# A change to a kernel

A Trainium2 kernel in raw Bass. Each change is traced through the code before it is run; then its result is given, and at the end why.

## The inputs

From the reference program:

~~~python
kernel_name = 'mk_hybrid_d1_jaxref_r8_bd9ab5'
~~~

The reference program's inputs, by name, type and shape:

~~~text
L0_attn_a_x: float32 [4, 1024, 256]
L0_attn_a_lora_start_indices: int32 [4]
L0_attn_a_Wq: float32 [256, 256]
L0_attn_a_Aq: float32 [4, 16, 256]
L0_attn_a_Bq: float32 [4, 256, 16]
L0_attn_a_Wk: float32 [256, 256]
L0_attn_a_Ak: float32 [4, 16, 256]
L0_attn_a_Bk: float32 [4, 256, 16]
L0_attn_a_Wv: float32 [256, 256]
L0_attn_a_Av: float32 [4, 16, 256]
L0_attn_a_Bv: float32 [4, 256, 16]
L0_attn_a_Wo: float32 [256, 256]
L0_attn_a_Ao: float32 [4, 16, 256]
L0_attn_a_Bo: float32 [4, 256, 16]
L0_attn_b_w_in: float32 [256, 1288]
L0_attn_b_conv_w: float32 [768, 4]
L0_attn_b_conv_b: float32 [768]
L0_attn_b_dt_bias: float32 [8]
L0_attn_b_A_log: float32 [8]
L0_attn_b_D: float32 [8]
L0_attn_b_norm_w: float32 [512]
L0_attn_b_w_out: float32 [512, 256]
L0_ffn_Wr: float32 [256, 4]
L0_ffn_br: float32 [4]
L0_ffn_Wg: float32 [4, 256, 1024]
L0_ffn_Wu: float32 [4, 256, 1024]
L0_ffn_Wd: float32 [4, 1024, 256]
~~~

## The kernel

This version passes the check below. Parts that the changes do not touch are left out, as marked.

~~~python
from contextlib import ExitStack
import numpy as np
import concourse.bass as bass
from concourse import mybir
F32 = mybir.dt.float32
F32R = mybir.dt.float32r
BF16 = mybir.dt.bfloat16
I32 = mybir.dt.int32
U32 = mybir.dt.uint32
ALU = mybir.AluOpType
ACT = mybir.ActivationFunctionType
AX = mybir.AxisListType.X
P = 128
BATCH, SEQ, D = 4, 1024, 256
DT = D // P
T = SEQ // P
NT = BATCH * T
HEADS, DH = 16, 16
GROUP = 4
GROUPS = HEADS // GROUP
ADAPTERS, RANK = 4, 16
EXPERTS, FF = 4, 1024
SLOTS = NT + EXPERTS - 1
# ... lines 24 to 28 left out
class Semaphores:
    def __init__(self, nc, ctx):
        self.nc, self.ctx, self.held = nc, ctx, {}
    def __call__(self, name):
        if name not in self.held:
            self.held[name] = self.ctx.enter_context(self.nc.semaphore(name))
# ... lines 35 to 43 left out
    def __init__(self, eng, sem, base=0):
        self.eng, self.sem, self.base, self.n = eng, sem, base, 0
# ... lines 46 to 53 left out
    step(nc.vector.memset(var_eps, 0.0), wait=False)
# ... lines 55 to 59 left out
def attention(nc, X, C, A):
# ... lines 61 to 65 left out
    HEAD_BANKS = 3
    STEPS = [(c, j) for c in range(2) for j in range(HALF * (c + 1))]
    NS = len(STEPS)
    CORE = 2 * NS
# ... lines 70 to 123 left out
    for U in range(UNITS):
# ... lines 125 to 141 left out
    with ExitStack() as held, ExitStack() as ctx:
        sems = Semaphores(nc, held)
        def sb(name, shape, dt=F32):
            return ctx.enter_context(nc.sbuf_tensor("a_" + name, shape, dt))
        def sem(name):
            return sems("a_" + name)
        ps_e = ctx.enter_context(nc.psum_tensor("a_ps_e", [P, HEAD_BANKS, 512], F32))
        ps_m = ctx.enter_context(nc.psum_tensor("a_ps_m", [P, BANKS, 512], F32))
        ps_a = ctx.enter_context(nc.psum_tensor("a_ps_a", [P, 512], F32))
# ... lines 151 to 173 left out
        x_t = sb("x_t", [P, DT, SEQ])
        raw = sb("raw", [P, 4, 512])
        swapped = sb("swapped", [P, 2, 512])
        high = sb("high", [P, 2, 512])
        low = sb("low", [P, 2, 512])
        q_st = sb("q_st", [P, BUFS, SEQ], F32R)
        k_st = sb("k_st", [P, BUFS, SEQ], F32R)
        vals = sb("vals", [P, 2, T, (HEADS + 1) * 17])
        peak = sb("peak", [P, 2, 2, T, 2])
# ... lines 183 to 188 stand in the diff
        w_in, b_in, x_in, tables_in = sem("w_in"), sem("b_in"), [sem(f"x_in{b}") for b in range(BATCH)], sem("tables_in")
        rope_in = sem("rope_in")
# ... lines 191 to 197 left out
        rotated, high_ready, low_ready = sem("rotated"), sem("high_ready"), sem("low_ready")
        scr_out = [sem(f"scr_out{i}") for i in range(2)]
        pair_in = [C["sems"](f"rows_pair{i}") for i in range(BUFS)]
        rows_in = [C["sems"](f"rows_top{i}") for i in range(BUFS)]
# ... lines 202 to 205 left out
        out_in = [sem(f"out_in{c}") for c in range(2)]
        sums_in = [sem(f"sums_in{c}") for c in range(2)]
# ... lines 208 to 215 stand in the diff
            x = A["x"]
            for m, name in enumerate("qkvo"):
                sp.dma_start(w_nat[:, m], A["W" + name].rearrange("(t p) d -> p t d", p=P)).then_inc(w_in, 16)
            for half in range(2):
                sp.dma_start(X[:, half * HALF:(half + 1) * HALF], x[:, half * HALF:(half + 1) * HALF]
# ... lines 221 to 226 left out
            for n in range(2):
                for par in range(2):
                    for half in range(2):
                        sp.dma_start(scr[n][par, :, 2, :, half * 512:(half + 1) * 512],
                                     high[:, n]).then_inc(scr_filled, 16)
            def swap(blk, i):
                sp.wait_ge(piece_act, ACT_NO["qk", blk, i] + 1)
                if blk >= 1 or i >= 2:
# ... lines 235 to 247 stand in the diff
                sp.dma_start(sums_d[(U // 2) % 2, c, U % 2], acc[16:P:32, c]).then_inc(sums_out[c], 16)
                if b >= 1 and g < 2:
                    sp.wait_ge(piece_ps, PIECE_NO["out", b - 1, 3] + 1)
                for u in range(GROUP):
# ... lines 252 to 257 stand in the diff
                if B >= 1:
                    sp.wait_ge(inverse_out[c], 16 * B)
# ... lines 260 to 270 left out
                             ).then_inc(den_in[c], 16)
# ... lines 272 to 284 stand in the diff
                for n in range(CORE):
# ... lines 286 to 292 left out
                        spread_inverse(U // 2 - 1, 1)
# ... lines 294 to 304 stand in the diff
                        store_inverse(U // 2, 0)
# ... lines 306 to 308 left out
            gather_sums(UNITS - 1, 1)
# ... lines 310 to 315 stand in the diff
            step(nc.vector.memset(causal[:, 0:512 - P], 0.0))
# ... lines 317 to 327 left out
            def moments(b):
                for t in range(b * T, (b + 1) * T):
                    step(nc.vector.bn_stats(stats[:, t], X[:, t]), wait=t + 1 == (b + 1) * T)
# ... lines 331 to 350 left out
            def add_out(b, i):
                e = "out", b, i
                dve.wait_ge(piece_ps, PIECE_NO[e] + 1)
                to = X[:, b * T + 2 * i:b * T + 2 * i + 2]
# ... lines 355 to 433 left out
        def _(pool):
# ... lines 435 to 445 left out
            def rotate(blk, i, part):
                half = slice(i // 2 * 512, i // 2 * 512 + 512)
                base = (4 * (blk - 1) + i) * 2
                if part == 0:
                    pool.wait_ge(swap_in[i], 32 * (blk + 1))
                    nc.gpsimd.tensor_tensor(raw[:, i], raw[:, i], rope[:, 0, half], ALU.mult).then_inc(pool_step, 1)
                elif part == 1:
                    nc.gpsimd.tensor_tensor(swapped[:, i % 2], swapped[:, i % 2], rope[:, 1, half], ALU.mult
                                            ).then_inc(pool_step, 1)
                else:
                    pool.wait_ge(pool_step, base + 2)
# ... lines 457 to 463 stand in the diff
                    pool.wait_ge(scr_out[k], 96 * (blk + 1))
                if p == 0:
                    pool.wait_ge(scr_filled, 16 * 8)
                if p >= BUFS:
                    pool.wait_ge(shifted_ps, ((p - BUFS) // 2 + 1) * 2 * CORE)
                for n, to in enumerate((q_st, k_st)):
# ... lines 470 to 485 left out
            def scale(B, c):
                pool.wait_ge(den_in[c], 16 * (B + 1))
                pool.wait_ge(out_in[c], 64 * (2 * B + 2))
# ... lines 489 to 494 stand in the diff
                select(0, m)
# ... lines 496 to 513 left out
            ROPE_AT = {6: (0, 0), 7: (0, 1), 8: (0, 2), 9: (1, 0), 10: (1, 1), 11: (1, 2), 12: (2, 0), 13: (2, 1),
                       14: (2, 2), 15: (0, 3), 17: (1, 3), 19: (3, 0), 21: (3, 1), 23: (3, 2)}
            for U in range(UNITS):
                b, g = U // GROUPS, U % GROUPS
                more = b + 1 < BATCH
                for n in range(CORE):
                    if DIAG[n // 2]:
                        mask(U, n)
                    if g % 2 == 1 and more and n in ROPE_AT:
                        i, part = ROPE_AT[n]
                        if part < 3:
                            rotate(2 * b + 2 + g // 2, i, part)
                        else:
# ... lines 527 to 532 stand in the diff
                        load(2 * (U + 2))
                    for p in MAX_AT.get(U * CORE + n - 1, []):
# ... lines 535 to 545 left out
        def _(act):
            def evacuate(e):
# ... lines 548 to 554 left out
                elif what == "qk":
                    if k >= 1:
                        act.wait_ge(low_ready, 4 * (k - 1) + i + 1)
                    nc.scalar.copy(raw[:, i], bank).then_inc(piece_act, 1)
                elif what == "v":
                    if k >= 2 and i == 0:
                        act.wait_ge(pv_done, (k - 1) * GROUPS * NS)
                    if k == 0 and i == 0:
                        act.wait_ge(ones_ready, 1)
                    to = vals[:, k % 2, 2 * i:2 * i + 2].rearrange("p t (h c) -> p t h c", c=17)[:, :, 0:HEADS, 0:DH]
                    nc.scalar.copy(to, bank.rearrange("p (t h d) -> p t h d", t=2, h=HEADS)).then_inc(piece_act, 1)
                else:
                    if k >= 2:
                        act.wait_ge(rows_in[(k - 2) % BUFS], 32 * ((k - 2) // BUFS + 1))
                    nc.scalar.copy(less_t[:, k % 2], bank[0:2 * T, 0:P]).then_inc(piece_act, 1)
            def round_high(blk, i):
                act.wait_ge(rotated, 4 * blk + i + 1)
                if blk == 0 and i == 0:
# ... lines 573 to 579 stand in the diff
                    act.wait_ge(sums_out[c], 16 * U)
                    act.wait_ge(out_in[c], 64 * U)
                nc.scalar.copy(acc[:, c], ps_a[:]).then_inc(acc_sb, 1)
            def exponential(U, n):
                N = U * CORE + n
                if N >= RING:
                    act.wait_ge(pv_done, (N - RING) // 2 + 1)
                q0 = begin(n // 2)
                for r in range(2):
# ... lines 589 to 594 stand in the diff
                act.dma_start(a_cat[:, m], A["A" + name].rearrange("e r d -> (e r) d")).then_inc(tables_in, 16)
            for m in range(4):
                act.wait_ge(wt_ps, m + 1)
                nc.scalar.copy(w_t[:, m], ps_e[:, m % HEAD_BANKS, :].rearrange("p (t d) -> p t d", t=DT)).then_inc(wt_sb, 1)
            act.dma_start(rope[:], A["rope"]).then_inc(rope_in, 16)
            for m in range(4):
                act.wait_ge(wt_ps, 5 + m)
                nc.scalar.copy(b_t[:, m], ps_e[0:64, (4 + m) % HEAD_BANKS, 0:D]).then_inc(wt_sb, 1)
# ... lines 603 to 608 left out
            for k in range(CUTS[0]):
                if k in AMID:
                    evacuate(AMID[k])
                if k in (25, 33, 41, 49):
                    round_high(1, (25, 33, 41, 49).index(k))
            for U in range(UNITS):
                b, g = U // GROUPS, U % GROUPS
                more = b + 1 < BATCH
                for n in range(CORE):
                    exponential(U, n)
# ... lines 619 to 624 stand in the diff
                        take_sums(U, 0)
                    if g % 2 == 1 and more and n in (11, 14, 21):
                        round_high(2 * b + 2 + g // 2, (11, 14, 21).index(n))
                    if g % 2 == 0 and U >= 2 and (U - 1) // GROUPS + 1 < BATCH and n == 2:
                        round_high((U - 1) // GROUPS * 2 + 2 + (U - 1) % GROUPS // 2, 3)
            take_sums(UNITS - 1, 1)
        @block.tensor
        def _(pe):
            ident = C["ident"]
            pe.wait_ge(w_in, 16 * 4)
            for m in range(4):
                if m >= HEAD_BANKS:
                    pe.wait_ge(wt_sb, m - HEAD_BANKS + 1)
                for d in range(DT):
                    for o in range(2):
                        last = nc.tensor.transpose(ps_e[:, m % HEAD_BANKS, d * D + o * P:d * D + o * P + P],
                                                   w_nat[:, m, o, d * P:(d + 1) * P], ident)
                last.then_inc(wt_ps, 1)
            pe.wait_ge(b_in, 16 * 8)
            for m in range(4):
                pe.wait_ge(wt_sb, 4 + m - HEAD_BANKS + 1)
                for o in range(2):
                    last = nc.tensor.transpose(ps_e[0:64, (4 + m) % HEAD_BANKS, o * P:(o + 1) * P],
# ... lines 648 to 659 left out
            def low_rank(b, m):
# ... lines 661 to 664 left out
                for d in range(DT):
                    last = nc.tensor.matmul(bank[:, d * D:(d + 1) * D], a_sel[:, m, d * P:(d + 1) * P], b_t[:, m],
# ... lines 667 to 779 left out
        sems.clear("a_")
def routed_ffn(nc, X, C, F, name):
    FT = FF // P
    HALVES = 2
    PER = NT // HALVES
    XE = 4
    MARKS = 3
    with ExitStack() as held, ExitStack() as ctx:
        sems = Semaphores(nc, held)
        def sb(n, shape, dt=F32):
            return ctx.enter_context(nc.sbuf_tensor(name + n, shape, dt))
        def sem(n):
            return sems(name + n)
        ps_g = ctx.enter_context(nc.psum_tensor(name + "ps_g", [P, 2, 512], F32))
        ps_u = ctx.enter_context(nc.psum_tensor(name + "ps_u", [P, 2, 512], F32))
        ps_h = ctx.enter_context(nc.psum_tensor(name + "ps_h", [P, 2, 512], F32))
        ps_x = ctx.enter_context(nc.psum_tensor(name + "ps_x", [P, 512], F32))
# ... lines 797 to 803 stand in the diff
        mean_var = sb("mean_var", [P, NT, 2])
        var_eps = sb("var_eps", [P, NT])
        rstd = sb("rstd", [P, NT])
        logits = sb("logits", [P, NT, EXPERTS])
        w_sums = sb("w_sums", [P, EXPERTS])
# ... lines 809 to 827 left out
        owner = sb("owner", [P, 2, SLOTS])
        owner_i = sb("owner_i", [P, SLOTS], I32)
        marks = sb("marks", [P, 2, MARKS, SLOTS])
        token = sb("token", [P, SLOTS])
        token_i = sb("token_i", [P, SLOTS], U32)
        scale = sb("scale", [P, SLOTS])
        xe_stats = sb("xe_stats", [P, 2, 6])
# ... lines 835 to 841 stand in the diff
        flat = X[:].rearrange("p t d -> p (t d)")
# ... lines 843 to 857 stand in the diff
        xt_ps, xt_sb, logits_ps, logits_sb, turned_ps, shifted, exp_ready = (
            sem(n) for n in ("xt_ps", "xt_sb", "logits_ps", "logits_sb", "turned_ps", "shifted", "exp_ready"))
        hot_ready, rank_ps, owner_ready, row_ready, slot_ready, weight_ready, token_ps, scale_ps, token_ready = (
            sem(n) for n in ("hot_ready", "rank_ps", "owner_ready", "row_ready", "slot_ready", "weight_ready", "token_ps",
                             "scale_ps", "token_ready"))
# ... lines 863 to 868 stand in the diff
            sem(n) for n in ("gate_ps", "gate_sb", "up_ps", "hid_ready", "ht_ps", "ht_lo", "ht_hi", "y_ps", "row_sb"))
        def fetches(k, n):
            return 16 * (F["turn"] * len(range(k, SLOTS, XE)) + len(range(k, n, XE)))
        def sends(k, n):
            return 16 * (F["turn"] * len(range(k, SLOTS, 2)) + len(range(k, n, 2)))
# ... lines 874 to 880 left out
        def _(sp):
            sp.wait_ge(cleared, 1)
            sp.dma_start(w_r[:, :, 0:EXPERTS], F["Wr"].rearrange("(t p) e -> p t e", p=P)).then_inc(loaded, 16)
            sp.dma_start(b_r[:], F["br"].rearrange("(a e) -> a e", a=1).to_broadcast([P, EXPERTS])).then_inc(loaded, 16)
            sp.dma_start(lanes[:], F["lanes"]).then_inc(loaded, 16)
            for e in range(EXPERTS):
                for k, w in enumerate(("Wg", "Wu")):
                    sp.dma_start(w_gu[:, e, :, k], F[w][e].rearrange("(t p) f -> p t f", p=P)).then_inc(w_in[e], 16)
# ... lines 889 to 897 stand in the diff
                back = y_rows.rearrange("(t p) d -> p t d", p=P)
                for b in range(BATCH):
                    sp.dma_start(X[:, b * T:(b + 1) * T], back[:, b * T:(b + 1) * T]).then_inc(returned[b], 16)
        @block.vector
        def _(dve):
            step = Steps(dve, step_done)
            nc.vector.memset(w_r[:], 0.0).then_inc(cleared, 1)
            nc.vector.memset(ones_f, 1.0).then_inc(cleared, 1)
            step(nc.vector.memset(ones_b[:], 1.0), wait=False)
            step(nc.vector.memset(ones[:], 1.0), wait=False)
            step(nc.vector.tensor_copy(before_b[:], C["before"]))
            def moments(b):
                for t in range(b * T, (b + 1) * T):
                    step(nc.vector.bn_stats(C["stats"][:, t], X[:, t]), wait=t + 1 == (b + 1) * T)
                for t in range(b * T, (b + 1) * T):
                    step(nc.vector.bn_aggr(mean_var[:, t], C["stats"][:, t]), wait=t + 1 == (b + 1) * T)
                nc.vector.tensor_scalar(var_eps[:, b * T:(b + 1) * T], mean_var[:, b * T:(b + 1) * T, 1], LN_EPS, None,
                                        ALU.add).then_inc(var_ready, 1)
# ... lines 916 to 934 left out
            def scores(h):
                some = slice(h * PER, (h + 1) * PER)
# ... lines 937 to 982 left out
            dve.wait_ge(saved, 16 * BATCH)
# ... lines 984 to 986 left out
            step(nc.vector.tensor_tensor(at_slot[:, :, 1], at_slot[:, :, 0],
                                         C["tile_tokens"].unsqueeze(2).to_broadcast(wide), ALU.mult), wait=False)
            nc.vector.tensor_scalar(at_slot[:, :, 2], at_slot[:, :, 0], lanes[:, 0:1], None, ALU.mult).then_inc(slot_ready, 1)
            for q in range(4):
                some = slice(q * T, (q + 1) * T)
                nc.vector.tensor_tensor(at_row[:, some], taken[:, some].unsqueeze(2).to_broadcast([P, T, P]),
                                        lanes[:, 1:1 + P].unsqueeze(1).to_broadcast([P, T, P]), ALU.is_equal
                                        ).then_inc(row_ready, 1)
            step(nc.vector.tensor_scalar(owner[:, 0, :], C["slot_no"], first[:, 1:2], None, ALU.is_ge))
            for e in range(2, EXPERTS):
# ... lines 997 to 1002 stand in the diff
            step(nc.vector.tensor_tensor(token[:], token[:], marks[:, 0, 1], ALU.add))
            step(nc.vector.tensor_tensor(token[:], token[:], marks[:, 0, 2], ALU.add))
# ... lines 1005 to 1030 left out
            def center(j):
# ... lines 1032 to 1034 left out
                nc.vector.tensor_scalar(xe_n[:, j % 2], xe[:, j % XE], xe_mv[:, j % 2, 0:1], xe_rs[:, j % 2:j % 2 + 1],
                                        ALU.subtract, ALU.mult).then_inc(xe_normed, 1)
            def take(j):
                dve.wait_ge(xe_ps, j + 1)
                nc.vector.tensor_copy(xe_hi[:], ps_x[:, 0:D]).then_inc(xe_sb, 1)
                dve.wait_ge(xe_sb, j + 1)
                nc.vector.tensor_tensor(xe_lo[:], ps_x[:, 0:D], xe_hi[:].bitcast(F32), ALU.subtract
                                        ).then_inc(xe_split, 1)
            def combine(j):
                dve.wait_ge(up_ps, j + 1)
                dve.wait_ge(gate_sb, j + 1)
# ... lines 1046 to 1059 stand in the diff
            center(0)
            stats(1)
# ... lines 1062 to 1078 left out
            if F["turn"] == 0:
                for b in range(BATCH):
                    dve.wait_ge(returned[b], 16)
                    for t in range(b * T, (b + 1) * T):
                        last = nc.vector.bn_stats(C["stats"][:, t], X[:, t])
                step(last)
        @block.gpsimd
        def _(pool):
            def fetch(j):
                if j >= XE:
                    pool.wait_ge(row_sb, j - XE + 1)
                nc.gpsimd.indirect_dma_start(
# ... lines 1091 to 1096 stand in the diff
                    out=y_rows, out_offset=bass.IndirectOffsetOnAxis(ap=token_i[:, j:j + 1], axis=0),
                    in_=rows[:, j % 2], in_offset=None, bounds_check=NT * P - 1, oob_is_err=False
# ... lines 1099 to 1106 left out
                inverse_root(nc, rstd[:, b * T:(b + 1) * T], var_eps[:, b * T:(b + 1) * T], C).then_inc(rstd_ready, 1)
            pool.wait_ge(saved, 16 * BATCH)
# ... lines 1109 to 1116 stand in the diff
                if j >= 1:
# ... lines 1118 to 1123 stand in the diff
        @block.scalar
        def _(act):
            def raise_high(n):
                e, d = PIECES[n]
                act.wait_ge(w_in[e], 32)
                nc.scalar.copy(w_hi[:, e, d], columns(e)[:, d]).then_inc(hi_ready, 1)
            def turned(g):
# ... lines 1131 to 1133 left out
                nc.scalar.copy(xn_t[:, :, g % 4], (ps_g, ps_u)[g % 2][:]).then_inc(xt_sb, 1)
            def take_logits(h):
                act.wait_ge(logits_ps, h + 1)
                if h >= 1:
                    act.wait_ge(turned_ps, h)
                nc.scalar.copy(logits_t, ps_h[:, h]).then_inc(logits_sb, 1)
# ... lines 1140 to 1156 left out
            def activate(j):
                act.wait_ge(gate_ps, j + 1)
                if j >= 1:
                    act.wait_ge(hid_ready, j)
# ... lines 1161 to 1167 stand in the diff
        @block.tensor
        def _(pe):
            ident = C["ident"]
            def turn_group(g):
# ... lines 1172 to 1174 left out
                for t in range(4):
                    for d in range(DT):
                        last = nc.tensor.transpose(bank[:, d, t * P:(t + 1) * P], X[:, 4 * g + t, d * P:(d + 1) * P], ident)
                last.then_inc(xt_ps, 1)
            def sum_weights():
                pe.wait_ge(cleared, 2)
                pe.wait_ge(loaded, 48)
                for d in range(DT):
                    last = nc.tensor.matmul(ps_y[:, 0:32], ones_f, w_r[:, d], start=(d == 0), stop=(d == DT - 1))
                last.then_inc(sums_ps, 1)
            def route(h):
                pe.wait_ge(xt_sb, 4 * h + 4)
                for d in range(DT):
                    for u in range(4):
                        last = nc.tensor.matmul(ps_h[32 * u:32 * u + 32, h, :], w_r[:, d], xn_t[:, d, u], start=(d == 0),
                                                stop=(d == DT - 1), tile_position=(0, 32 * u))
                last.then_inc(logits_ps, 1)
            def turn_logits(h):
# ... lines 1193 to 1195 left out
                for k in range(4):
                    last = nc.tensor.transpose((ps_x, ps_y)[h][:, k * P:(k + 1) * P], logits_t[:, k * P:(k + 1) * P],
# ... lines 1198 to 1215 left out
            def find(which, to, done):
                for t in range(NT):
                    if which == 0 and t % T == 0:
                        pe.wait_ge(row_ready, t // T + 1)
                    last = nc.tensor.matmul(to[:, 0:MARKS * SLOTS], at_row[:, t],
# ... lines 1221 to 1226 left out
            def turn(j):
# ... lines 1228 to 1230 left out
                for d in range(DT):
                    last = nc.tensor.transpose(ps_x[:, d * P:(d + 1) * P], xe_n[:, j % 2, d * P:(d + 1) * P], ident)
                last.then_inc(xe_ps, 1)
            def up(j, e):
# ... lines 1235 to 1238 left out
                for k, ps, done in ((0, ps_g, gate_ps), (1, ps_u, up_ps)):
                    for c in range(FF // 512):
                        col = k * FF + c * 512
                        high = w_hi[:, bass.ds(e, 1), :, col:col + 512]
                        low = w_gu[:, bass.ds(e, 1), :, k, c * 512:(c + 1) * 512].bitcast(F32R)
                        terms = [(xe_hi, high), (xe_hi, low), (xe_lo, high)]
                        for n, (x, w) in enumerate(terms):
                            if x is xe_lo and col == 0:
                                pe.wait_ge(xe_split, j + 1)
                            for d in range(DT):
                                last = nc.tensor.matmul(ps[:, c], x[:, d * P:(d + 1) * P],
# ... lines 1250 to 1267 stand in the diff
                for f in range(FT):
                    last = nc.tensor.transpose(ps_h[:, f // 4, (f % 4) * P:(f % 4 + 1) * P], hid[:, f * P:(f + 1) * P],
                                               ident)
                last.then_inc(ht_ps, 1)
            def expert_of(j):
                return pe.value_load(owner_i[0:1, j:j + 1], min_val=0, max_val=EXPERTS - 1)
            turn(0)
            for j in range(SLOTS):
                up(j, expert_of(j))
                if j == 0:
# ... lines 1278 to 1288 stand in the diff
    ZT = INNER // P
    HALF = T // 2
    PER = MHEADS // 2
# ... lines 1292 to 1294 left out
    with ExitStack() as ctx:
        def sb(n, shape, dt=F32):
            return ctx.enter_context(nc.sbuf_tensor("m_" + n, shape, dt))
        def sem(n):
            return C["sems"]("m_" + n)
        def ps(n, banks=1):
            return ctx.enter_context(nc.psum_tensor("m_ps_" + n, [P, banks, 512], F32))
        ps_r, ps_t, ps_b, ps_y, ps_o, ps_s, ps_z = ps("r", 2), ps("t"), ps("b"), ps("y"), ps("o"), ps("s"), ps("z")
# ... lines 1303 to 1344 left out
        loaded, fixed, step_done, act_fixed, stats_ready, rstd_ready, stats_step = (
            sem(n) for n in ("loaded", "fixed", "step_done", "act_fixed", "stats_ready", "rstd_ready", "stats_step"))
# ... lines 1347 to 1353 left out
        turned_ps, gram_ps, b_ready, decay_ready, masked, mix_ready, xdt_ready, xds_ready = (
            sem(n) for n in ("turned_ps", "gram_ps", "b_ready", "decay_ready", "masked", "mix_ready", "xdt_ready",
                             "xds_ready"))
# ... lines 1357 to 1542 left out
            def keep(b, t):
                N = b * T + t
                pool.wait_ge(xn_ready, N + 1)
                nc.gpsimd.tensor_tensor(X[:, N], X[:, N], xn[:, t], ALU.add).then_inc(xn_added, 1)
# ... lines 1547 to 1839 left out
def constants():
# ... lines 1841 to 1853 left out
    table[:, 5 * P + 1:5 * P + 1 + SLOTS] = np.arange(SLOTS)
    table[:, 5 * P + 1 + SLOTS:5 * P + 1 + SLOTS + NT] = P * np.arange(NT)
    table[:, CONSTS - 1] = -0.5
    lanes = np.concatenate([i[:, None], np.tile(i[None, :], (P, 1))], 1).astype(np.float32)
    return {"const_table": table, "const_rope": rope, "const_lanes": lanes}
# ... lines 1859 to 1867 stand in the diff
            "upto": table[:, 4 * P:5 * P],
            "minus_half": table[:, CONSTS - 1:CONSTS],
            "adapter": table[:, 5 * P:5 * P + 1],
            "slot_no": table[:, 5 * P + 1:5 * P + 1 + SLOTS],
            "tile_tokens": table[:, 5 * P + 1 + SLOTS:CONSTS - 1],
# ... lines 1873 to 1878 stand in the diff
            def _(sp):
                sp.dma_start(table[:], I["const_table"]).then_inc(begun, 16)
                sp.wait_ge(begun, 16)
        for phase in phases:
            phase(nc, X, C, I, out)
# ... lines 1884 to 1889 stand in the diff
    def phase(nc, X, C, I, out):
        F = {k: I["L0_ffn_" + k] for k in ("Wr", "br", "Wg", "Wu", "Wd")}
        F["lanes"] = I["const_lanes"]
        F["x_rows"] = nc.dram_tensor(which + "x_rows", (NT * P, D), F32, kind="Internal").ap()
        F["turn"] = ("g1_", "g2_").index(which)
        F["y_rows"] = (nc.dram_tensor(which + "y_rows", (NT * P, D), F32, kind="Internal").ap() if F["turn"] == 0
# ... lines 1896 to 1902 left out
def kernel(**inputs):
# ... lines 1904 to 1907 left out
    I = {k: nc.dram_tensor(k, a.shape, mybir.dt.from_np(a.dtype), kind="ExternalInput").ap()
# ... lines 1909 to 1912 left out
~~~

## The check

Each version is built for the chip and then run in the instruction-level simulator with its race detector on. The run must end, and the outputs must be finite and agree with the reference within bounds. A version can fail by a data race, a semaphore race, a deadlock, NaN or inf, wrong values, a read of memory that it has not written, or a refusal by the build. The simulator fills memory that was never written with NaN and refuses most reads of bytes that still belong to an earlier tile. The race detector takes semaphore waits and drains, with what follows from them, as order. Queue order serves between TensorE's matmuls and transposes, except in the row-tile case below; on another engine it does not order a compute instruction's write after an earlier compute instruction's read, whatever the distance. It also counts as data races, when nothing orders them, two engines on one PSUM bank and 32-partition quadrant, reads included; two matmuls from different row tiles of one tiling mode into one bank and quadrant; and two Pool instructions in which different Q7 cores both read or both write the same 16 partitions, the cores being counted from each operand's start partition. A wait on an engine's compute instruction covers its earlier compute instructions. Most reads of SBUF or PSUM bytes last written under another tensor's name are refused, padding included.

## Change 1, to the kernel above

~~~diff
--- before.py
+++ after.py
@@ -183,6 +183,9 @@
         less = sb("less", [P, 2, 2 * T])
         less_t = low_and_less[64:64 + 2 * T, 0].rearrange("p (a q) -> p a q", a=2)
         stats = C["stats"]
+        wd_raw, wd_high = raw[:].rearrange("p i q -> p (i q)"), x_t[:].rearrange("p t q -> p (t q)")
+        wd_rows = C["wd_rows"].rearrange("(e p) (t a d) -> e p t a d", p=P, t=FF // P, a=2)
+        WD_AT = {12 * CORE + 8 + 16 * e: e for e in range(EXPERTS)}
         scr = [nc.dram_tensor(f"a_scr_{n}", (2, HEADS // 2, 4, DH, SEQ), F32, kind="Internal").ap() for n in "qk"]
         sums_d = nc.dram_tensor("a_sums", (2, 2, 2, GROUP, 512), F32, kind="Internal").ap()
         inverse_d = nc.dram_tensor("a_inverse", (2, 2, 2 * GROUP, 512), F32, kind="Internal").ap()
@@ -208,8 +211,19 @@
         inverse_out = [sem(f"inverse_out{c}") for c in range(2)]
         den_in = [sem(f"den_in{c}") for c in range(2)]
         inverted, normed = sem("inverted"), sem("normed")
+        wd_in, wd_rounded, wd_less, wd_out = (sem(n) for n in ("wd_in", "wd_rounded", "wd_less", "wd_out"))
         def rows(r):
             return slice(64 * r, 64 * r + 64)
+        def parts(blk, i):
+            return high[:, i % 2], low[:, i % 2]
+        def keep(eng, blk, i):
+            eng.wait_ge(low_ready, 4 * blk + i + 1)
+            n, half = i % 2, i // 2
+            to = scr[n][blk % 2, :, :, :, half * 512:(half + 1) * 512]
+            hi, lo = parts(blk, i)
+            for c, part in enumerate(((hi, hi, None, lo), (hi, lo, None, hi))[n]):
+                if part is not None:
+                    eng.dma_start(to[:, c], part).then_inc(scr_out[i % 2], 16)
         block = ctx.enter_context(nc.Block())
         @block.sync
         def _(sp):
@@ -235,13 +249,6 @@
                     sp.wait_ge(rotated, 4 * blk + i - 1)
                 for odd in range(2):
                     sp.dma_start(swapped[1 - odd:P:2, i % 2], raw[odd:P:2, i]).then_inc(swap_in[i], 16)
-            def keep(blk, i):
-                sp.wait_ge(low_ready, 4 * blk + i + 1)
-                n, half = i % 2, i // 2
-                to = scr[n][blk % 2, :, :, :, half * 512:(half + 1) * 512]
-                for c, part in enumerate(((high, high, None, low), (high, low, None, high))[n]):
-                    if part is not None:
-                        sp.dma_start(to[:, c], part[:, i % 2]).then_inc(scr_out[i % 2], 16)
             def collect(U, c):
                 sp.wait_ge(acc_sb, 2 * U + c + 1)
                 b, g = U // GROUPS, U % GROUPS
@@ -252,6 +259,17 @@
                     at = 64 * (g % 2) + DH * u
                     sp.dma_start(out_t[at:at + DH, g // 2, c * 512:(c + 1) * 512], acc[32 * u:32 * u + DH, c]
                                  ).then_inc(out_in[c], 16)
+            def load_down(e):
+                sp.wait_ge(low_ready, 4 * 2 * BATCH)
+                if e >= 1:
+                    sp.wait_ge(wd_out, 32 * e)
+                sp.dma_start(wd_raw.rearrange("p (t d) -> p t d", d=D), A["Wd"][e].rearrange("(t p) d -> p t d", p=P)
+                             ).then_inc(wd_in, 16)
+            def store_down(e):
+                sp.wait_ge(wd_less, 4 * (e + 1))
+                for a, part in enumerate((wd_high, wd_raw)):
+                    sp.dma_start(wd_rows[e, :, :, a], part.rearrange("p (t d) -> p t d", d=D)
+                                 ).then_inc(wd_out, 16)
             def gather_sums(U, c):
                 B = U // 2
                 sp.wait_ge(sums_out[c], 16 * (U + 1))
@@ -272,13 +290,13 @@
             for i in range(4):
                 swap(0, i)
             for i in range(4):
-                keep(0, i)
+                keep(sp, 0, i)
             for b in range(1, BATCH):
                 sp.dma_start(X[:, b * T:(b + 1) * T], x[:, b * T:(b + 1) * T]).then_inc(x_in[b], 16)
             for i in range(4):
                 swap(1, i)
             for i in range(4):
-                keep(1, i)
+                keep(sp, 1, i)
             for U in range(UNITS):
                 b, g = U // GROUPS, U % GROUPS
                 more = b + 1 < BATCH
@@ -294,11 +312,15 @@
                     if g % 2 == 1 and more and n in (4, 6, 8, 11):
                         swap(2 * b + 2 + g // 2, (4, 6, 8, 11).index(n))
                     if g % 2 == 1 and more and n in (17, 19):
-                        keep(2 * b + 2 + g // 2, (17, 19).index(n))
+                        keep(sp, 2 * b + 2 + g // 2, (17, 19).index(n))
                     if g % 2 == 0 and U >= 2 and (U - 1) // GROUPS + 1 < BATCH and n in (3, 6):
-                        keep((U - 1) // GROUPS * 2 + 2 + (U - 1) % GROUPS // 2, 2 + (3, 6).index(n))
+                        keep(sp, (U - 1) // GROUPS * 2 + 2 + (U - 1) % GROUPS // 2, 2 + (3, 6).index(n))
                     if n == (22 if g == 0 else 11):
                         collect(U, 0)
+                    if U * CORE + n in WD_AT:
+                        load_down(WD_AT[U * CORE + n])
+                    if U * CORE + n - 13 in WD_AT:
+                        store_down(WD_AT[U * CORE + n - 13])
                     if n == 13 and U % 2 == 1:
                         gather_sums(U, 0)
                     if n == 18 and U % 2 == 1:
@@ -310,6 +332,7 @@
             store_inverse(UNITS // 2 - 1, 1)
             spread_inverse(UNITS // 2 - 1, 1)
             sp.wait_ge(normed, UNITS)
+            sp.wait_ge(wd_out, 32 * EXPERTS)
         @block.vector
         def _(dve):
             step = Steps(dve, dve_step)
@@ -457,7 +480,8 @@
                     nc.gpsimd.tensor_tensor(raw[:, i], raw[:, i], swapped[:, i % 2], ALU.add).then_inc(rotated, 1)
             def remainder(blk, i):
                 pool.wait_ge(high_ready, 4 * blk + i + 1)
-                nc.gpsimd.tensor_tensor(low[:, i % 2], raw[:, i], high[:, i % 2], ALU.subtract).then_inc(low_ready, 1)
+                hi, lo = parts(blk, i)
+                nc.gpsimd.tensor_tensor(lo, raw[:, i], hi, ALU.subtract).then_inc(low_ready, 1)
             def load(p):
                 blk = p // 4
                 for k in range(2):
@@ -489,6 +513,11 @@
                 k = B % 2
                 nc.gpsimd.tensor_tensor(out_t[:, k, c * 512:(c + 1) * 512], out_t[:, k, c * 512:(c + 1) * 512], den[:, c],
                                         ALU.mult).then_inc(normed, 1)
+            def lower_down(e, k):
+                pool.wait_ge(wd_rounded, 4 * e + k + 1)
+                some = slice(512 * k, 512 * k + 512)
+                nc.gpsimd.tensor_tensor(wd_raw[:, some].bitcast(F32R), wd_raw[:, some], wd_high[:, some], ALU.subtract
+                                        ).then_inc(wd_less, 1)
             inverse_std(0)
             pool.wait_ge(picked_ready, 1)
             for m in range(4):
@@ -527,6 +556,9 @@
                             remainder(2 * b + 2 + g // 2, i)
                     if g % 2 == 0 and U >= 2 and (U - 1) // GROUPS + 1 < BATCH and n in (1, 4):
                         remainder((U - 1) // GROUPS * 2 + 2 + (U - 1) % GROUPS // 2, 2 + (1, 4).index(n))
+                    for k in range(4):
+                        if U * CORE + n - 6 - 2 * k in WD_AT:
+                            lower_down(WD_AT[U * CORE + n - 6 - 2 * k], k)
                     if n == 0 and U >= 1 and U + 1 < UNITS:
                         load(2 * (U + 1) + 1)
                     if n == 14 and U + 2 < UNITS:
@@ -573,7 +605,7 @@
                     act.wait_ge(scr_filled, 16 * 8)
                 if blk >= 1 or i >= 2:
                     act.wait_ge(scr_out[i % 2], 48 * (2 * blk + i // 2))
-                nc.scalar.copy(high[:, i % 2].bitcast(F32R), raw[:, i]).then_inc(high_ready, 1)
+                nc.scalar.copy(parts(blk, i)[0].bitcast(F32R), raw[:, i]).then_inc(high_ready, 1)
             def take_sums(U, c):
                 act.wait_ge(pv_done, U * NS + (FIRST_HALF, SECOND_HALF)[c])
                 if U >= 1:
@@ -589,6 +621,13 @@
                     act.wait_ge(shifted_ps, 2 * N + r + 1)
                     nc.scalar.activation(probs[:, N % RING, r, q0:], ps_e[:, (2 * N + r) % HEAD_BANKS, q0:], ACT.Exp,
                                          scale=DH ** -0.5).then_inc(exp_done, 1)
+            def round_down(e, k):
+                if k == 0:
+                    act.wait_ge(wd_in, 16 * (e + 1))
+                    if e >= 1:
+                        act.wait_ge(wd_out, 32 * e)
+                some = slice(512 * k, 512 * k + 512)
+                nc.scalar.copy(wd_high[:, some].bitcast(F32R), wd_raw[:, some]).then_inc(wd_rounded, 1)
             act.dma_start(starts_i[:], A["starts"].rearrange("(a n) -> a n", a=1).to_broadcast([64, ADAPTERS])
                           ).then_inc(tables_in, 16)
             for m, name in enumerate("qkvo"):
@@ -619,6 +658,9 @@
                     for e in pieces_after(U, n):
                         if e in ACT_NO:
                             evacuate(e)
+                    for k in range(4):
+                        if U * CORE + n - 5 - 2 * k in WD_AT:
+                            round_down(WD_AT[U * CORE + n - 5 - 2 * k], k)
                     if U >= 1 and n == 2:
                         take_sums(U - 1, 1)
                     if n == 10:
@@ -797,7 +839,9 @@
         ps_y = ctx.enter_context(nc.psum_tensor(name + "ps_y", [P, 512], F32))
         w_gu = sb("w_gu", [P, EXPERTS, DT, 2, FF])
         w_hi = sb("w_hi", [P, EXPERTS, DT, 2 * FF], F32R)
-        w_d = sb("w_d", [P, EXPERTS, FT, D])
+        with nc.sbuf_tensor(name + "later", [P, 4608 + P], F32) as held_later:
+            later = held_later[:]
+        w_d = sb("w_d", [P, 2, FT, 2 * D], F32R)
         w_r = sb("w_r", [P, DT, 32])
         lanes = sb("lanes", [P, 1 + P])
         b_r = sb("b_r", [P, EXPERTS])
@@ -835,7 +879,6 @@
         xe_mv = sb("xe_mv", [P, 2, 2])
         xe_ve = sb("xe_ve", [P, 2])
         xe_rs = sb("xe_rs", [P, 2])
-        later = w_d[:].rearrange("p e f d -> p (e f d)")
         xn_t = later[:, 0:4096].rearrange("p (a g q) -> p a g q", a=DT, g=4)
         logits_t = later[:, 4096:4608]
         ones_f = later[:, 4608:4608 + P]
@@ -843,15 +886,16 @@
         at_row = flat[:, 0:2048].bitcast(BF16).rearrange("p (t c) -> p t c", c=P)
         free = 2048 + NT * (MARKS + 1) * SLOTS // 2
         at_slot = flat[:, 2048:free].bitcast(BF16).rearrange("p (t m s) -> p t m s", t=NT, m=MARKS + 1)
-        hid_t = flat[:, 0:FF]
-        rows = flat[:, FF:FF + 2 * D].rearrange("p (a d) -> p a d", a=2)
+        hid_hi, hid_lo = C["hid"]
+        row_index = sb("row_index", [P, SLOTS], U32)
+        rows = flat[:, 2 * FF:2 * FF + 2 * D].rearrange("p (a d) -> p a d", a=2)
         xe = flat[:, free:free + XE * D].rearrange("p (a d) -> p a d", a=XE)
         xe_n = flat[:, free + XE * D:free + (XE + 2) * D].rearrange("p (a d) -> p a d", a=2)
         gate, hid = (flat[:, free + (XE + 2) * D + FF * k:free + (XE + 2) * D + FF * (k + 1)] for k in range(2))
         xe_hi = sb("xe_hi", [P, D], F32R)
         xe_lo = sb("xe_lo", [P, D], F32R)
         warm = sb("warm", [P, 1])
-        loaded, saved, cleared, wd_in = (sem(n) for n in ("loaded", "saved", "cleared", "wd_in"))
+        loaded, saved, cleared, index_ready = (sem(n) for n in ("loaded", "saved", "cleared", "index_ready"))
         w_in = [sem(f"w_in{e}") for e in range(EXPERTS)]
         sums_ps, sums_taken = sem("sums_ps"), sem("sums_taken")
         step_done, var_ready, rstd_ready = (sem(n) for n in ("step_done", "var_ready", "rstd_ready"))
@@ -863,6 +907,7 @@
         hi_ready, lo_ready, scale_ready = (sem(n) for n in ("hi_ready", "lo_ready", "scale_ready"))
         fetched = [C["sems"](f"rows_fetched{k}") for k in range(XE)]
         sent = [C["sems"](f"rows_sent{k}") for k in range(2)]
+        streamed = [C["sems"](f"rows_streamed{k}") for k in range(2)]
         spread, rs_ready, xe_normed, xe_ps, xe_sb, xe_split = (
             sem(n) for n in ("spread", "rs_ready", "xe_normed", "xe_ps", "xe_sb", "xe_split"))
         gate_ps, gate_sb, up_ps, hid_ready, ht_ps, ht_lo, ht_hi, y_ps, row_sb = (
@@ -889,9 +934,6 @@
             tiled = x_rows.rearrange("(t p) d -> p t d", p=P)
             for b in range(BATCH):
                 sp.dma_start(tiled[:, b * T:(b + 1) * T], X[:, b * T:(b + 1) * T]).then_inc(saved, 16)
-            sp.wait_ge(turned_ps, HALVES)
-            for e in range(EXPERTS):
-                sp.dma_start(w_d[:, e], F["Wd"][e].rearrange("(t p) d -> p t d", p=P)).then_inc(wd_in, 16)
             if F["turn"] == 0:
                 for k in range(2):
                     sp.wait_ge(sent[k], sends(k, SLOTS))
@@ -997,6 +1039,8 @@
                 step(nc.vector.tensor_scalar(owner[:, 1, :], C["slot_no"], first[:, e:e + 1], None, ALU.is_ge))
                 step(nc.vector.tensor_tensor(owner[:, 0, :], owner[:, 0, :], owner[:, 1, :], ALU.add))
             nc.vector.tensor_copy(owner_i[:], owner[:, 0, :]).then_inc(owner_ready, 1)
+            step(nc.vector.tensor_scalar(owner[:, 1, :], owner[:, 0, :], float(P), lanes[:, 0:1], ALU.mult, ALU.add))
+            nc.vector.tensor_copy(row_index[:], owner[:, 1, :]).then_inc(index_ready, 1)
             dve.wait_ge(token_ps, 1)
             step(nc.vector.tensor_copy(marks[:, 0], ps_g[:, 0, 0:MARKS * SLOTS].rearrange("p (m s) -> p m s", m=MARKS)))
             step(nc.vector.tensor_scalar(token[:], marks[:, 0, 0], -float(NT * P), float(NT * P), ALU.mult, ALU.add))
@@ -1046,14 +1090,19 @@
                 nc.vector.tensor_tensor(hid, gate, ps_u[:].rearrange("p b f -> p (b f)"), ALU.mult
                                         ).then_inc(hid_ready, 1)
             def hidden(j):
-                dve.wait_ge(ht_ps, j + 1)
-                nc.vector.tensor_copy(hid_t[:, 0:512], ps_h[:, 0]).then_inc(ht_lo, 1)
+                for c in range(2):
+                    dve.wait_ge(ht_hi, 2 * j + c + 1)
+                    some = slice(c * 512, (c + 1) * 512)
+                    nc.vector.tensor_tensor(hid_lo[:, some], ps_h[:, c], hid_hi[:, some].bitcast(F32), ALU.subtract
+                                            ).then_inc(ht_lo, 1)
             def result(j):
                 dve.wait_ge(y_ps, j + 1)
                 if j >= 2:
                     dve.wait_ge(sent[j % 2], sends(j % 2, j))
-                nc.vector.scalar_tensor_tensor(rows[:, j % 2], ps_y[:, 0:D], scale[:, j:j + 1], xe[:, j % XE], ALU.mult,
-                                               ALU.add).then_inc(row_sb, 1)
+                step(nc.vector.scalar_tensor_tensor(rows[:, j % 2], ps_y[:, 0:D], scale[:, j:j + 1], xe[:, j % XE],
+                                                    ALU.mult, ALU.add))
+                nc.vector.scalar_tensor_tensor(rows[:, j % 2], ps_y[:, D:2 * D], scale[:, j:j + 1], rows[:, j % 2],
+                                               ALU.mult, ALU.add).then_inc(row_sb, 1)
             for n in range(4, len(PIECES)):
                 lower(n)
             stats(0)
@@ -1091,6 +1140,13 @@
                     out=xe[:, j % XE], out_offset=None, in_=x_rows,
                     in_offset=bass.IndirectOffsetOnAxis(ap=token_i[:, j:j + 1], axis=0),
                     bounds_check=NT * P - 1, oob_is_err=False).then_inc(fetched[j % XE], 16)
+            def stream(j):
+                if j >= 2:
+                    pool.wait_ge(y_ps, j - 1)
+                nc.gpsimd.indirect_dma_start(
+                    out=w_d[:, j % 2].rearrange("p f d -> p (f d)"), out_offset=None, in_=C["wd_rows"],
+                    in_offset=bass.IndirectOffsetOnAxis(ap=row_index[:, j:j + 1], axis=0),
+                    bounds_check=EXPERTS * P - 1, oob_is_err=False).then_inc(streamed[j % 2], 16)
             def send(j):
                 pool.wait_ge(row_sb, j + 1)
                 nc.gpsimd.indirect_dma_start(
@@ -1109,8 +1165,12 @@
             pool.wait_ge(token_ready, 1)
             for j in range(3):
                 fetch(j)
+            pool.wait_ge(index_ready, 1)
+            pool.wait_ge(turned_ps, HALVES)
             root(0)
             root(1)
+            for j in range(2):
+                stream(j)
             for j in range(SLOTS):
                 if j + 2 < SLOTS:
                     root(j + 2)
@@ -1118,6 +1178,8 @@
                     send(j - 1)
                 if j + 3 < SLOTS:
                     fetch(j + 3)
+                if 2 <= j + 1 < SLOTS:
+                    stream(j + 1)
             send(SLOTS - 1)
             for k in range(2):
                 pool.wait_ge(sent[k], sends(k, SLOTS))
@@ -1161,7 +1223,8 @@
                 nc.scalar.activation(gate, ps_g[:].rearrange("p b f -> p (b f)"), ACT.Silu).then_inc(gate_sb, 1)
             def hidden(j):
                 act.wait_ge(ht_ps, j + 1)
-                nc.scalar.copy(hid_t[:, 512:1024], ps_h[:, 1]).then_inc(ht_hi, 1)
+                for c in range(2):
+                    nc.scalar.copy(hid_hi[:, c * 512:(c + 1) * 512], ps_h[:, c]).then_inc(ht_hi, 1)
             for j in range(SLOTS):
                 activate(j)
                 hidden(j)
@@ -1250,18 +1313,23 @@
                                                         w[:, :, d].rearrange("p a f -> p (a f)"),
                                                         start=(n == d == 0), stop=(n == len(terms) - 1 and d == DT - 1))
                     last.then_inc(done, 1)
-            def down(j, e):
-                pe.wait_ge(ht_lo, j + 1)
-                pe.wait_ge(ht_hi, j + 1)
+            def down(j):
+                w = w_d[:, j % 2]
+                pe.wait_ge(streamed[j % 2], sends(j % 2, j + 1))
                 if j == 0:
-                    pe.wait_ge(wd_in, 16 * EXPERTS)
                     pe.wait_ge(scale_ready, 1)
                 if j >= 1:
                     pe.wait_ge(row_sb, j)
                 for f in range(FT):
-                    last = nc.tensor.matmul(ps_y[:, 0:D], hid_t[:, f * P:(f + 1) * P],
-                                            w_d[:, bass.ds(e, 1), f].rearrange("p a d -> p (a d)"), start=(f == 0),
-                                            stop=(f == FT - 1))
+                    if f % 4 == 0:
+                        pe.wait_ge(ht_hi, 2 * j + f // 4 + 1)
+                    nc.tensor.matmul(ps_y[:], hid_hi[:, f * P:(f + 1) * P], w[:, f], start=(f == 0), stop=False,
+                                     skip_group_check=True)
+                for f in range(FT):
+                    if f % 4 == 0:
+                        pe.wait_ge(ht_lo, 2 * j + f // 4 + 1)
+                    last = nc.tensor.matmul(ps_y[:, 0:D], hid_lo[:, f * P:(f + 1) * P], w[:, f, 0:D], start=False,
+                                            stop=(f == FT - 1), skip_group_check=True)
                 last.then_inc(y_ps, 1)
             def turn_hidden(j):
                 pe.wait_ge(hid_ready, j + 1)
@@ -1278,11 +1346,11 @@
                     pe.wait_ge(weight_ready, 3)
                     find(1, ps_y, scale_ps)
                 if j >= 1:
-                    down(j - 1, expert_of(j - 1))
+                    down(j - 1)
                 if j + 1 < SLOTS:
                     turn(j + 1)
                 turn_hidden(j)
-            down(SLOTS - 1, expert_of(SLOTS - 1))
+            down(SLOTS - 1)
         ctx.close()
         sems.clear(name)
 def mamba(nc, X, C, M):
@@ -1859,9 +1927,12 @@
 CONSTS = 5 * P + 1 + SLOTS + NT + 1
 def program(nc, I, out, phases):
     with ExitStack() as ctx:
+        with ExitStack() as under:
+            hid = [under.enter_context(nc.sbuf_tensor("hidden_" + k, [P, FF], F32R)) for k in ("high", "less")]
         X = ctx.enter_context(nc.sbuf_tensor("x_res", [P, NT, D], F32))
         table = ctx.enter_context(nc.sbuf_tensor("table", [P, CONSTS], F32))
         C = {
+            "hid": hid,
             "ident": table[:, 0:P],
             "neg": table[:, P:3 * P].rearrange("p (a k) -> p a k", a=2),
             "before": table[:, 3 * P:4 * P],
@@ -1873,6 +1944,7 @@
         }
         C["stats"] = ctx.enter_context(nc.sbuf_tensor("row_statistics", [P, NT, 6], F32))
         C["sems"] = Semaphores(nc, ctx)
+        C["wd_rows"] = nc.dram_tensor("down_rows", (EXPERTS * P, 2 * FF // P * D), F32, kind="Internal").ap()
         C["begun"] = begun = ctx.enter_context(nc.semaphore("begun"))
         with nc.Block() as block:
             @block.sync
@@ -1884,6 +1956,7 @@
 def phase_attention(nc, X, C, I, out):
     A = {k: I["L0_attn_a_" + k] for k in ("Wq", "Wk", "Wv", "Wo", "Aq", "Ak", "Av", "Ao", "Bq", "Bk", "Bv", "Bo")}
     A["x"] = I["L0_attn_a_x"].rearrange("b (t p) d -> p (b t) d", p=P)
+    A["Wd"] = I["L0_ffn_Wd"]
     A["starts"], A["rope"] = I["L0_attn_a_lora_start_indices"], I["const_rope"]
     attention(nc, X, C, A)
 def phase_ffn(which):
~~~

### Trace

1. The hunks in order.
 - Attention: views `wd_raw` over `raw`, `wd_high` over `x_t`, and `wd_rows` over DRAM; table `WD_AT`.
 - Four `a_` semaphores; `parts`; `keep` moved and given an engine.
 - SP: `load_down`, `store_down` and a last wait. Pool: `lower_down`. ACT: `round_down`.
 - FFN: `w_d` becomes [P,2,8,512] F32R over the freed `later`. `hid_hi`/`hid_lo` come from `C["hid"]`. `rows` moves; `row_index`, `index_ready` and `streamed` are new.
 - SP drops its `turned_ps` wait and the Wd load.
 - DVE: index, `hidden`, `result`. Pool: `stream`. ACT: `hidden`. PE: `down`.
 - Program: `hid` is allocated and freed under `x_res`; `down_rows` is added.

2. `keep` and `parts`. `parts(blk, i)` returns `high[:, i % 2], low[:, i % 2]`, the same slices as before. The three DMAs and the increments of `scr_out[i % 2]` match the deleted function. Nothing changes.

3. Schedule numbers. HALF=4, so NS=4+8=12, CORE=24, UNITS=16. `WD_AT` keys are 296 (U12 n8), 312 (U13 n0), 328 (U13 n16) and 344 (U14 n8). Rounds come at key+5,7,9,11, lowers at +6,8,10,12, stores at +13. The last store is at 357, below 384, so every piece runs.

4. Is `raw` free at load 0? `load_down` waits `low_ready` for 4*2*4=32, all eight blocks. The last remainders, blk 7 i 2 and 3, are issued at U12 n1 and n4, before key 296. They are the last readers of `raw`, after swap, rotate and round. Loads e≥1 wait `wd_out` 32e, which follows both stores. Closed.

5. Is `x_t` free when ACT writes `wd_high` at N=301? The write follows `wd_in`, hence `low_ready` 32, hence the batch 3 qk pieces on PE. The v pieces of batch 3 feed `vals` for U12, and ACT evacuates them itself after a PE wait. The placement of pieces is left out, but batch 3's PV at U12 needs them. Printed `out` pieces concern the output projection. No later printed read of `x_t` exists.

6. Semaphores per e. `wd_in` has one DMA in flight: load e+1 needs `wd_out` 32(e+1), after `wd_less`, after `wd_rounded`, after `wd_in`. `wd_out` has two DMAs, and every wait is for their full sum 32e, before any further store. Can an intermediate value satisfy a wait? No, all totals are exact. `wd_less` counts 4(e+1), `wd_rounded` 4e+k+1. These match.

7. Deadlock in attention. SP at 309 waits for Pool at 308, which waits for ACT at 307. Those need only SP work at lower positions, such as load 0 at 296. For e=1, the store at 325 needs Pool 324 and ACT 323. For e=3, load 344, ACT 349 to 355, store 357. The SP collect at U12 n22 comes after the store, and ACT by N=307 needs collects of U11 at most. No cycle.

8. DRAM layout. `down_rows` is (512, 4096), and `(t a d)` is 8*2*256=4096. High goes to a=0, low to a=1. SP copies F32 to F32 without a cast. Pool writes `wd_raw` in place elementwise, from wd_raw−wd_high, which is legal. The last `wd_out` wait is for 128, before the block ends.

9. Aliases. `hid` is two tensors of 4 KiB, freed before `x_res`, so they lie on flat 0:1024 and 1024:2048. `rows` is flat 2048:2560. NT*4*35/2=2240, so free=4288, and `xe`, `xe_n`, `gate`, `hid` end at 7872 of 8192. Does hid or `rows` hit live `at_row` or `at_slot`? ACT writes `hid_hi` after `ht_ps`, from `turn_hidden(0)`, which PE issues after `find(1)`; `rows` is written after `y_ps`. Both matrices are dead by then. Each hid half is written under its own name before its reads, and X is restored under its own name by `returned`.

10. `w_d` is 2*8*512*4=32 KiB, as before, over the 18,944 bytes of `later`. Its readers are PE: `sum_weights`, `route`, `turn_logits`. Pool waits `turned_ps` 2 before `stream(0)`, replacing SP's wait. Each stream writes its whole half before reads under `w_d`. The destination is F32R from F32, a cast; the Trainium skill (DMA: Bandwidth & Descriptors) allows a cast only for GpSimd-issued DMAs, and this one is. `row_index` adds 140 bytes; the total cannot be formed.

11. Index. `owner*128 + lanes[:,0]` lies in 0..511, within the bound 511. `owner[:, 1]` was last read by a waited step; the new step is waited before the U32 copy; `index_ready` reaches Pool. The row needs `first` replicated on all partitions. Its making is left out, while `owner` is already computed on all partitions from it.

12. Stream trips. `stream(0)` and `stream(1)` have no y wait. `stream(2)`, at j=1 after `send(0)`, waits `y_ps` 1: `down(0)` is done. `stream(34)` waits 33, from `down(32)`. `down(j)` waits `sends(j%2, j+1)`: 16, 16, 32, and at j=34 16*18=288, plus 288 in turn 1. One DMA per semaphore is in flight, and the counts persist in C["sems"] with the turn offset. Closed.

13. Hidden. ACT copies bank 0, bank 1, with `ht_hi` at 2j+1, 2j+2. DVE reads bank c after `ht_hi` 2j+c+1, so both are never on one bank. DVE has one PSUM input. `down(j)` waits both counters up to 2j+2 before `turn_hidden(j+1)` rewrites `ps_h`. ACT's next write of `hid_hi` waits `ht_ps`, after `down(j)` on PE and so after DVE's read. Closed.

14. `down`. f=0 has start=True over all 512 columns; the other fifteen add. Columns 0:256 get hi·hi + lo·hi, columns 256:512 get hi·lo. Columns 256:512 never see stop; the Trainium skill (PSUM — Partial Sum Buffer) states `last_mm` has no effect, and group checks are skipped. The output is one bank. `row_sb` j precedes the overwrite.

15. `result` is scale*first + xe, waited by `step`, then scale*second + rows, in place, with `row_sb` on the second. `sent` is waited before the first write. Fetches waiting on `row_sb` cover both. The terms sum correctly.

16. Weighing. No fault is met. The riskiest new access is the stream into `w_d` over `later` and over a half still in use, closed by `pool.wait_ge(turned_ps, HALVES)` and `pool.wait_ge(y_ps, j - 1)`. Left-out use of `x_t` and the unformed SBUF total remain. The forecast is that the version passes.

Verdict before the run: it passes the check (chance of passing: 80 in 100).

### Result

The version passed the check. It also gave the right result on a Trainium2 chip.

## Why change 1 passed

A near version failed with a data race:

~~~text
RaceCondition: Single-core race (core 0)
WRITE(x_res) without proper synchronization with prior op READ(x_res) which is PE instruction #2653, but this WRITE is only synchronized with PE instructions through #2648.
Prior Instruction I-12906 :  PE Matmult out=[dt.float32@g1_ps_g_set+256:[[1024, 128], [1, 128]]] in=[dt.float32@table_set:[[709, 128], [1, 128]], dt.float32@x_res_set+512:[[8192, 128], [1, 128]]] start_tensor_calc=True stop_tensor_calc=True is_transpose=True tile_size=(128, 128) tile_position=(0, 0) 
Current Instruction I-10969 : DVE Memset out=[dt.float32@x_res_set+512:[[8192, 128], [1, 128]]] mode=Const constant=1065353216  update:S[g1_cleared]++1
~~~

From that version to this one (the hunks that bear on the fault; 3 others are left out):

~~~diff
--- before.py
+++ after.py
@@ -840,5 +840,7 @@
         w_gu = sb("w_gu", [P, EXPERTS, DT, 2, FF])
         w_hi = sb("w_hi", [P, EXPERTS, DT, 2 * FF], F32R)
-        w_d = sb("w_d", [P, 1, FT, 2 * D], F32R)
+        with nc.sbuf_tensor(name + "later", [P, 4608 + P], F32) as held_later:
+            later = held_later[:]
+        w_d = sb("w_d", [P, 2, FT, 2 * D], F32R)
         w_r = sb("w_r", [P, DT, 32])
         lanes = sb("lanes", [P, 1 + P])
@@ -878,15 +880,14 @@
         xe_ve = sb("xe_ve", [P, 2])
         xe_rs = sb("xe_rs", [P, 2])
-        later = X[:].rearrange("p t d -> p (t d)")
         xn_t = later[:, 0:4096].rearrange("p (a g q) -> p a g q", a=DT, g=4)
-        logits_t = later[:, 0:512]
-        ones_f = later[:, 512:640]
+        logits_t = later[:, 4096:4608]
+        ones_f = later[:, 4608:4608 + P]
         flat = X[:].rearrange("p t d -> p (t d)")
         at_row = flat[:, 0:2048].bitcast(BF16).rearrange("p (t c) -> p t c", c=P)
         free = 2048 + NT * (MARKS + 1) * SLOTS // 2
         at_slot = flat[:, 2048:free].bitcast(BF16).rearrange("p (t m s) -> p t m s", t=NT, m=MARKS + 1)
-        hid_hi, hid_lo = sb("hid_hi", [P, FF], F32R), sb("hid_lo", [P, FF], F32R)
+        hid_hi, hid_lo = C["hid"]
         row_index = sb("row_index", [P, SLOTS], U32)
-        rows = flat[:, FF:FF + 2 * D].rearrange("p (a d) -> p a d", a=2)
+        rows = flat[:, 2 * FF:2 * FF + 2 * D].rearrange("p (a d) -> p a d", a=2)
         xe = flat[:, free:free + XE * D].rearrange("p (a d) -> p a d", a=XE)
         xe_n = flat[:, free + XE * D:free + (XE + 2) * D].rearrange("p (a d) -> p a d", a=2)
~~~

The place that could most easily have broken is scratch memory that DVE writes at the start of the FFN. `nc.vector.memset(ones_f, 1.0).then_inc(cleared, 1)` carries no wait on PE's reads of X. Here it is safe because `with nc.sbuf_tensor(name + "later", [P, 4608 + P], F32)` gives `later` storage apart from `x_res`, and `ones_f` is `later[:, 4608:4608 + P]`.

The near version had `later = X[:].rearrange(...)` and `ones_f = later[:, 512:640]`. Its message names exactly that pair. The DVE memset of 1.0 (1065353216) to `x_res_set+512`, 128 columns, races with a PE transpose that reads the same columns, X tile 2, d=0, in `turn_group`. The memset was ordered with PE only through #2648, and the read is #2653. The deciding rule is the check's: accesses by two engines to the same bytes, at least one of them a write, need an order made by semaphore waits and drains, with what follows from them, and here none orders the write after the read.

The new storage is shared in turn with `w_d`, likely at the same address. `pool.wait_ge(turned_ps, HALVES)` holds the first streams until PE has turned the last logits, and `pool.wait_ge(y_ps, j - 1)` guards each reused half.

The near version also gave `w_d` a single slot, `[P, 1, FT, 2 * D]`. How its `stream` indexed that slot and what it waited for are not in the printed hunks, so whether it had a second fault there cannot be told.

The trace in hindsight. Steps 10 and 12 close the reuse of the storage: the turned logits guard the change from `later` to `w_d`, and `y_ps` guards each half. The near version's fault does not turn on these waits but on where `ones_f` lies. The recounts agree: 296 to 357, free=4288, end 7872, 18,944 bytes, 288.

The trace did not ask why the unguarded memset of `ones_f` is safe; separate storage answers it.

Step 5 rested on left-out piece placement and reads of `x_t`; step 9 on where the allocator puts the freed `hid` tensors; step 10 partly on the unseen place of `sum_weights` in PE's order; step 11 on how `first` is made. The pass settles the unformed SBUF total, and for the checker the left-out uses of `x_t`. The chip run gave right results.

To carry over. When a scratch view is moved onto another tensor, list its first writer as well as its readers: a memset at the start of a block with no wait is safe only if no other engine still reads that storage. When the storage is later reused, find the wait that follows its last reader.
